# A change to a kernel

A Trainium2 kernel in Tile. Each change is traced through the code before it is run; then its result is given, and at the end why.

## The reference

~~~python
import numpy as np
import jax
import jax.numpy as jnp
def _softmax(x, axis=-1):
    return jax.nn.softmax(x, axis=axis)
def _gelu(x):
    return jax.nn.gelu(x, approximate=True)
def _silu(x):
    return jax.nn.silu(x)
def _sigmoid(x):
    return jax.nn.sigmoid(x)
def _layernorm(x, axis=-1, eps=1e-05):
    m = jnp.mean(x, axis=axis, keepdims=True)
    v = jnp.var(x, axis=axis, keepdims=True)
    return (x - m) / jnp.sqrt(v + eps)
def _scatter_add(tgt, idx, src, axis=0):
    return tgt.at[idx].add(src)
def _segment_sum(src, seg, n):
    return jax.ops.segment_sum(src, seg, n)
kernel_name = 'mk_gnn_ffn_d1_gnn_r8_33d9b1'
def setup_inputs(seed: int=0):
    np.random.seed(seed)
    _w = jnp.asarray
    def _rec_inputs():
        import jax
        import jax.numpy as jnp
        _gk = jax.random.key(seed)
        x = -0.0002117 + 1 * jax.random.normal(jax.random.fold_in(_gk, 1), (6250, 512), jnp.float32)
        _s = jax.random.randint(jax.random.fold_in(_gk, 2), (50000,), 0, 6250, jnp.int32)
        _d = jax.random.randint(jax.random.fold_in(_gk, 3), (50000,), 0, 6250, jnp.int32)
        _loop = jnp.arange(6250, dtype=jnp.int32)
        src = jnp.concatenate([_s, _d, _loop])
        dst = jnp.concatenate([_d, _s, _loop])
        _o = jnp.argsort(dst, stable=True)
        src = src[_o]
        dst = dst[_o]
        return (x, src, dst)
    x, src, dst = _rec_inputs()
    def _L0_gnn_setup():
        import jax, jax.numpy as jnp
        import numpy as np
        N, E, D = (6250, 50000, 512)
        EPS = 1e-05
        key = jax.random.key(seed)
        ks = jax.random.split(key, 5)
        scale = 1.0 / np.sqrt(D)
        x = jax.random.normal(ks[0], (N, D), dtype=jnp.float32)
        edge_index = jax.random.randint(ks[1], (2, E), 0, N, dtype=jnp.int32)
        W_l = jax.random.normal(ks[2], (D, D), dtype=jnp.float32) * scale
        b_l = jnp.zeros((D,), dtype=jnp.float32)
        W_r = jax.random.normal(ks[3], (D, D), dtype=jnp.float32) * scale
        gamma = jnp.ones((D,), dtype=jnp.float32)
        beta = jnp.zeros((D,), dtype=jnp.float32)
        return {'x': x, 'edge_index': edge_index, 'W_l': W_l, 'b_l': b_l, 'W_r': W_r, 'gamma': gamma, 'beta': beta}
    _L0_gnn_all = _L0_gnn_setup()
    _L0_gnn_in = {k: v for k, v in _L0_gnn_all.items() if k in ('W_l', 'b_l', 'W_r', 'gamma', 'beta')}
    del _L0_gnn_all
    def _L0_ffn_setup():
        import jax, jax.numpy as jnp
        import numpy as np
        D, H, E, K = (512, 256, 8, 2)
        EPS = 1e-05
        def _ln(x, g, b):
            m = jnp.mean(x, axis=-1, keepdims=True)
            v = jnp.var(x, axis=-1, keepdims=True)
            return (x - m) * jax.lax.rsqrt(v + EPS) * g + b
        key = jax.random.key(seed)
        ks = jax.random.split(key, 12)
        s = 0.02
        return {'x': jax.random.normal(ks[0], (2, 256, D), jnp.float32), 'Wg1': jax.random.normal(ks[1], (D, 2 * E), jnp.float32) * s, 'bg1': jnp.zeros((2 * E,), jnp.float32), 'Wg2': jax.random.normal(ks[2], (2 * E, E), jnp.float32) * s, 'bg2': jnp.zeros((E,), jnp.float32), 'W1': jax.random.normal(ks[3], (E, D, H), jnp.float32) * s, 'b1': jnp.zeros((E, H), jnp.float32), 'g1': jnp.ones((E, H), jnp.float32), 'be1': jnp.zeros((E, H), jnp.float32), 'W2': jax.random.normal(ks[4], (E, H, H), jnp.float32) * s, 'b2': jnp.zeros((E, H), jnp.float32), 'g2': jnp.ones((E, H), jnp.float32), 'be2': jnp.zeros((E, H), jnp.float32), 'W3': jax.random.normal(ks[5], (E, H, D), jnp.float32) * s, 'b3': jnp.zeros((E, D), jnp.float32)}
    _L0_ffn_all = _L0_ffn_setup()
    _L0_ffn_in = {k: v for k, v in _L0_ffn_all.items() if k in ('Wg1', 'bg1', 'Wg2', 'bg2', 'W1', 'b1', 'g1', 'be1', 'W2', 'b2', 'g2', 'be2', 'W3', 'b3')}
    del _L0_ffn_all
    return {'x': x, 'src': src, 'dst': dst, 'L0_gnn_W_l': _L0_gnn_in['W_l'], 'L0_gnn_b_l': _L0_gnn_in['b_l'], 'L0_gnn_W_r': _L0_gnn_in['W_r'], 'L0_gnn_gamma': _L0_gnn_in['gamma'], 'L0_gnn_beta': _L0_gnn_in['beta'], 'L0_ffn_Wg1': _L0_ffn_in['Wg1'], 'L0_ffn_bg1': _L0_ffn_in['bg1'], 'L0_ffn_Wg2': _L0_ffn_in['Wg2'], 'L0_ffn_bg2': _L0_ffn_in['bg2'], 'L0_ffn_W1': _L0_ffn_in['W1'], 'L0_ffn_b1': _L0_ffn_in['b1'], 'L0_ffn_g1': _L0_ffn_in['g1'], 'L0_ffn_be1': _L0_ffn_in['be1'], 'L0_ffn_W2': _L0_ffn_in['W2'], 'L0_ffn_b2': _L0_ffn_in['b2'], 'L0_ffn_g2': _L0_ffn_in['g2'], 'L0_ffn_be2': _L0_ffn_in['be2'], 'L0_ffn_W3': _L0_ffn_in['W3'], 'L0_ffn_b3': _L0_ffn_in['b3']}
def reference(x, src, dst, L0_gnn_W_l, L0_gnn_b_l, L0_gnn_W_r, L0_gnn_gamma, L0_gnn_beta, L0_ffn_Wg1, L0_ffn_bg1, L0_ffn_Wg2, L0_ffn_bg2, L0_ffn_W1, L0_ffn_b1, L0_ffn_g1, L0_ffn_be1, L0_ffn_W2, L0_ffn_b2, L0_ffn_g2, L0_ffn_be2, L0_ffn_W3, L0_ffn_b3):
    import jax
    import jax.numpy as jnp
    def _L0_gnn_ref(x, edge_index, W_l, b_l, W_r, gamma, beta):
        import jax, jax.numpy as jnp
        import numpy as np
        N, E, D = (6250, 50000, 512)
        EPS = 1e-05
        n = x.shape[0]
        src, dst = (edge_index[0], edge_index[1])
        agg = jax.ops.segment_sum(x[src], dst, num_segments=n)
        cnt = jax.ops.segment_sum(jnp.ones((src.shape[0],), x.dtype), dst, num_segments=n)
        mean_agg = agg / jnp.maximum(cnt, 1.0)[:, None]
        h = mean_agg @ W_l.T + b_l + x @ W_r.T
        mu = jnp.mean(h, axis=0)
        var = jnp.var(h, axis=0)
        h = (h - mu) * jax.lax.rsqrt(var + EPS) * gamma + beta
        return jax.nn.relu(h) + x
    def _L0_ffn_ref(x, Wg1, bg1, Wg2, bg2, W1, b1, g1, be1, W2, b2, g2, be2, W3, b3):
        import jax, jax.numpy as jnp
        import numpy as np
        D, H, E, K = (512, 256, 8, 2)
        EPS = 1e-05
        def _ln(x, g, b):
            m = jnp.mean(x, axis=-1, keepdims=True)
            v = jnp.var(x, axis=-1, keepdims=True)
            return (x - m) * jax.lax.rsqrt(v + EPS) * g + b
        B, S, d = x.shape
        t = x.reshape(-1, d)
        logits = jax.nn.gelu(t @ Wg1 + bg1, approximate=False) @ Wg2 + bg2
        gates_full = jax.nn.softmax(logits, axis=-1)
        topv, topi = jax.lax.top_k(gates_full, K)
        topv = topv / jnp.sum(topv, axis=-1, keepdims=True)
        cw = jnp.sum(jax.nn.one_hot(topi, E, dtype=t.dtype) * topv[..., None], axis=1)
        h = jnp.einsum('td,edh->eth', t, W1) + b1[:, None, :]
        h = jax.nn.gelu(_ln(h, g1[:, None, :], be1[:, None, :]), approximate=False)
        h = jnp.einsum('eth,ehg->etg', h, W2) + b2[:, None, :]
        h = jax.nn.gelu(_ln(h, g2[:, None, :], be2[:, None, :]), approximate=False)
        o = jnp.einsum('eth,eho->eto', h, W3) + b3[:, None, :]
        out = jnp.einsum('te,eto->to', cw, o)
        return out.reshape(B, S, -1)
    edge_index = jnp.stack([src, dst])
    x = x + _L0_gnn_ref(_layernorm(x, axis=-1), edge_index, L0_gnn_W_l, L0_gnn_b_l, L0_gnn_W_r, L0_gnn_gamma, L0_gnn_beta)
    x = x + _L0_ffn_ref(_layernorm(x, axis=-1)[None], L0_ffn_Wg1, L0_ffn_bg1, L0_ffn_Wg2, L0_ffn_bg2, L0_ffn_W1, L0_ffn_b1, L0_ffn_g1, L0_ffn_be1, L0_ffn_W2, L0_ffn_b2, L0_ffn_g2, L0_ffn_be2, L0_ffn_W3, L0_ffn_b3)[0]
    return x
_drawn_inputs = setup_inputs
def setup_inputs(seed=0):
    import zlib
    import numpy as np
    out = dict(_drawn_inputs(seed))
    spreads = {'L0_gnn_b_l': (0.0, 0.8),
     'L0_gnn_gamma': (1.0, 0.2),
     'L0_gnn_beta': (0.0, 0.1),
     'L0_ffn_bg1': (0.0, 0.28),
     'L0_ffn_bg2': (0.0, 0.1),
     'L0_ffn_b1': (0.0, 0.545),
     'L0_ffn_g1': (1.0, 0.6),
     'L0_ffn_be1': (0.0, 0.8),
     'L0_ffn_b2': (0.0, 0.1),
     'L0_ffn_g2': (1.0, 0.6),
     'L0_ffn_be2': (0.0, 0.8),
     'L0_ffn_b3': (0.0, 0.1)}
    factors = {}
    for name, (base, spread) in spreads.items():
        noise = np.random.default_rng([zlib.crc32(name.encode()), seed]).standard_normal(out[name].shape)
        drawn = base * np.exp(spread * noise) if base else spread * noise
        out[name] = jnp.asarray(drawn.astype(out[name].dtype))
    for name, factor in factors.items():
        out[name] = (out[name] * factor).astype(out[name].dtype)
    return out
~~~

## The kernel

This version passes the check below. Parts that the changes do not touch are left out, as marked.

~~~python
from contextlib import ExitStack
import concourse.bass as bass
import concourse.tile as tile
from concourse import mybir
from concourse.bass import ds
from concourse.masks import make_identity
from concourse._compat import with_exitstack
F32 = mybir.dt.float32
I32 = mybir.dt.int32
AF = mybir.ActivationFunctionType
OP = mybir.AluOpType
AX = mybir.AxisListType
PSUM = bass.MemoryType.PSUM
DRAM = bass.MemoryType.DRAM
P = 128
EPS = 1e-5
OOB = 65536.0
def bcast_rows(ap, n):
    return bass.AP(tensor=ap.tensor, offset=ap.offset, ap=[[0, P], [1, n]])
@with_exitstack
def gnn_moe_kernel(ctx: ExitStack, tc: tile.TileContext, x, src, dst, wlT, b_l, wrT, gamma, beta,
                   wg1, bg1, wg2, bg2, w1, b1, g1T, be1T, w2, b2, g2T, be2T, w3, b3, out):
    nc = tc.nc
    N, D = x.shape
    NE = src.shape[0]
    E, _, H = w1.shape
    GH = wg1.shape[1]
    KD = D // P
    KH = H // P
    NT = -(-N // P)
    NP = NT * P
    NC = -(-NE // P)
    NB = -(-NC // P)
    HEAD = NP
    TRASH = HEAD + NB * P
    ROWS = TRASH + P
    W = D + 1
    assert D == 512 and H == 256 and N < OOB and ROWS < OOB
    def rows(t):
        return min(P, N - t * P)
    const = ctx.enter_context(tc.tile_pool(name="const", bufs=1))
    dram = ctx.enter_context(tc.tile_pool(name="dram", bufs=1, space=DRAM))
# ... lines 43 to 48 stand in the diff
    nc.vector.memset(ones, 1.0)
    mhalf = const.tile([P, E], F32, name="mhalf")
    nc.vector.memset(mhalf, -0.5)
    mr = const.tile([P, NT, 2], F32, name="mr")
    bn_a = const.tile([P, D], F32, name="bn_a")
    bn_b = const.tile([P, D], F32, name="bn_b")
    w1s = const.tile([P, KD, E, H], F32, name="w1s")
    def layernorm_stats(pool, src_tile, mv):
        st = pool.tile([P, 6], F32, name="st")
        nc.vector.bn_stats(st, src_tile)
        nc.vector.bn_aggr(mv, st)
        nc.vector.tensor_scalar(mv[:, 1:2], mv[:, 1:2], EPS, None, op0=OP.add)
        nc.gpsimd.tensor_tensor(mv[:, 1:2], mv[:, 1:2], mhalf[:, 0:1], op=OP.pow)
    with ExitStack() as gnn:
        big = gnn.enter_context(tc.tile_pool(name="big", bufs=1))
        edge = gnn.enter_context(tc.tile_pool(name="edge", bufs=1))
        first = ExitStack()
        prep = first.enter_context(tc.tile_pool(name="prep", bufs=1))
        work = first.enter_context(tc.tile_pool(name="rows", bufs=2))
        ps = gnn.enter_context(tc.tile_pool(name="ps", bufs=2, space=PSUM))
        wl = prep.tile([P, KD, D], F32, name="wl")
        wr = big.tile([P, KD, D], F32, name="wr")
        blb = big.tile([P, D], F32, name="blb")
        nc.sync.dma_start(wl, wlT.rearrange("(k p) o -> p k o", p=P))
        zero = prep.tile([P, W], F32, name="zero")
        nc.vector.memset(zero, 0.0)
        agg_v = agg_d.rearrange("(n p) c -> p n c", p=P)
        xn_T = []
        for t in range(NT):
            r = rows(t)
            xt = work.tile([P, D], F32, name="xt", bufs=4)
            if r < P:
                nc.vector.memset(xt, 0.0)
            nc.sync.dma_start(xt[:r], x[t * P:t * P + r, :])
            if t == 2:
                nc.sync.dma_start(wr, wrT.rearrange("(k p) o -> p k o", p=P))
                nc.sync.dma_start(blb, bcast_rows(b_l, D))
            layernorm_stats(work, xt, mr[:, t, :])
            nc.vector.tensor_scalar(xt, xt, mr[:, t, 0:1], mr[:, t, 1:2], op0=OP.subtract, op1=OP.mult)
            pt = ps.tile([P, KD, P], F32, name="pt")
            for k in range(KD):
                nc.tensor.transpose(pt[:, k, :], xt[:, k * P:(k + 1) * P], ident)
            xT = big.tile([P, KD, P], F32, name=f"xT{t}")
            xn_T.append(xT)
            nc.scalar.copy(xT, pt)
            py = ps.tile([P, D], F32, name="py")
            for k in range(KD):
                nc.tensor.matmul(py, xT[:, k, :], wl[:, k, :], start=(k == 0), stop=(k == KD - 1))
            yt = work.tile([P, D], F32, name="yt", bufs=3)
            nc.vector.tensor_copy(yt, py)
            nc.sync.dma_start(y_d[t * P:(t + 1) * P, :], yt)
        dst_i = prep.tile([P, NB, P], I32, name="dst_i")
        src_i = prep.tile([P, NB, P], I32, name="src_i")
        last_i = prep.tile([P, NB], I32, name="last_i")
        nc.vector.memset(dst_i, int(OOB))
        nc.vector.memset(src_i, 0)
        nc.vector.memset(last_i, -1)
        nfull, tail = NE // P, NE % P
        for tl, v in ((dst_i, dst), (src_i, src)):
            g0 = nfull // P
            nc.sync.dma_start(tl[:, :g0, :], v[:g0 * P * P].rearrange("(g p e) -> p g e", p=P, e=P))
            if nfull > g0 * P:
                nc.sync.dma_start(tl[:nfull - g0 * P, g0, :],
                                  v[g0 * P * P:nfull * P].rearrange("(p e) -> p e", e=P))
            if tail:
                q = nfull - g0 * P
                nc.sync.dma_start(tl[q:q + 1, g0, :tail],
                                  v[nfull * P:].rearrange("(p e) -> p e", p=1))
        with nc.allow_non_contiguous_dma(reason="one element of each chunk"):
            for g in range(NB):
                lo = 1 if g == 0 else 0
                hi = min(P, NC - g * P)
                nc.sync.dma_start(last_i[lo:hi, g:g + 1],
                                  bass.AP(tensor=dst.tensor, offset=dst.offset + (g * P + lo) * P - 1,
                                          ap=[[P, hi - lo], [1, 1]]))
        for n0 in range(0, ROWS // P, 19):
            n1 = min(ROWS // P, n0 + 19)
# ... lines 126 to 131 stand in the diff
        nc.vector.tensor_copy(dst_f, dst_i)
        nc.vector.tensor_copy(last_f, last_i)
        desc = prep.tile([P, NB + 1], F32, name="desc")
        ug = prep.tile([P, P], F32, name="ug")
        for g in range(NB):
            nc.vector.tensor_tensor(ug[:, 1:], dst_f[:, g, :P - 1], dst_f[:, g, 1:], op=OP.is_gt)
            nc.vector.tensor_tensor(ug[:, 0:1], last_f[:, g:g + 1], dst_f[:, g, 0:1], op=OP.is_gt)
            nc.vector.tensor_reduce(desc[:, g:g + 1], ug, AX.X, OP.add)
        nc.vector.tensor_reduce(desc[:, NB:], desc[:, :NB], AX.X, OP.add)
        pu = ps.tile([P, 1], F32, name="pt")
        nc.tensor.matmul(pu, ones, desc[:, NB:], start=True, stop=True)
        bad = edge.tile([P, 2], F32, name="bad")
        bad_i = edge.tile([P, 1], I32, name="bad_i")
        nc.vector.tensor_scalar(bad[:, 0:1], pu, 0.5, None, op0=OP.is_gt)
        nc.vector.tensor_scalar(bad[:, 1:2], bad[:, 0:1], OOB, None, op0=OP.mult)
        nc.vector.tensor_copy(bad_i, bad[:, 0:1])
        eq = prep.tile([P, P], F32, name="eq")
        hd = prep.tile([P, 2], F32, name="hd")
        chunk_i = prep.tile([P, NB], I32, name="chunk_i")
        nc.gpsimd.iota(chunk_i, pattern=[[P, NB]], base=HEAD, channel_multiplier=1)
        chunk_f = prep.tile([P, NB], F32, name="chunk_f")
        nc.vector.tensor_copy(chunk_f, chunk_i)
        for g in range(NB):
            nc.vector.tensor_tensor(eq[:, 1:], dst_f[:, g, 1:], dst_f[:, g, :P - 1], op=OP.is_equal)
            nc.vector.tensor_tensor(eq[:, 0:1], dst_f[:, g, 0:1], last_f[:, g:g + 1], op=OP.is_equal)
            nc.vector.scalar_tensor_tensor(idx_f[:, g, 1:], eq[:, 1:], OOB, dst_f[:, g, 1:],
                                           op0=OP.mult, op1=OP.add)
# ... lines 159 to 161 left out
            nc.vector.tensor_scalar(idx_f[:, g, :], idx_f[:, g, :], bad[:, 1:2], None, op0=OP.add)
# ... lines 163 to 165 left out
        scol = edge.tile([P, NB * P], I32, name="scol")
        icol = edge.tile([P, NB * P], I32, name="icol")
        for g in range(NB):
            for a, b in ((src_f, scol), (dst_f, dcol), (idx_f, icol)):
                pc = ps.tile([P, P], F32, name="pt")
                nc.tensor.transpose(pc, a[:, g, :], ident)
                nc.vector.tensor_copy(b[:, g * P:(g + 1) * P], pc)
# ... lines 173 to 176 left out
        work = second.enter_context(tc.tile_pool(name="chunks", bufs=2))
        def z_unit(t):
            pz = ps.tile([P, D], F32, name="py")
            for k in range(KD):
                nc.tensor.matmul(pz, xn_T[t][:, k, :], wr[:, k, :], start=(k == 0), stop=(k == KD - 1))
            nc.vector.tensor_add(xn_T[t].rearrange("p k q -> p (k q)"), pz, blb)
        def same(col):
            p = ps.tile([P, P], F32, name="pt")
            nc.tensor.transpose(p, col.to_broadcast([P, P]), ident)
            return p
        nz = 0
        for c in range(NC):
            xg = work.tile([P, D], F32, name="xg", bufs=6)
            nc.gpsimd.indirect_dma_start(
                out=xg, out_offset=None, in_=y_d[:, :],
                in_offset=bass.IndirectOffsetOnAxis(ap=scol[:, c:c + 1], axis=0))
            pd = same(dcol[:, c:c + 1])
            res = work.tile([P, W], F32, name="res", bufs=4)
            m = work.tile([P, P], F32, name="m", bufs=3)
            nc.vector.tensor_scalar(m, pd, dcol[:, c:c + 1], None, op0=OP.is_equal, op1=OP.add,
                                    accum_out=res[:, D:])
            pa = ps.tile([P, D], F32, name="pa")
            nc.tensor.matmul(pa, m, xg, start=True, stop=True)
            nc.scalar.copy(res[:, :D], pa)
            st = nc.gpsimd.indirect_dma_start(
                out=agg_d[:, :], out_offset=bass.IndirectOffsetOnAxis(ap=icol[:, c:c + 1], axis=0),
                in_=res, in_offset=None, bounds_check=ROWS - 1, oob_is_err=False)
            tc.declare_no_dep(st.ins, group="runs", reason="every row is written by one chunk")
            tc.add_to_no_dep_group("runs", st.ins)
            if (c + 1) * NT >= (nz + 1) * NC and nz < NT:
                z_unit(nz)
                nz += 1
        jrow = edge.tile([P, P], I32, name="jrow")
        nc.gpsimd.iota(jrow, pattern=[[1, P]], base=0, channel_multiplier=-1)
        before = edge.tile([P, P], F32, name="before")
        nc.vector.tensor_copy(before, jrow)
        nc.vector.tensor_scalar(before, before, 0.0, None, op0=OP.is_lt)
        trash_i = edge.tile([P, 1], I32, name="trash_i")
        nc.gpsimd.iota(trash_i, pattern=[[0, 1]], base=TRASH, channel_multiplier=1)
        trash = edge.tile([P, 1], F32, name="trash")
        nc.vector.tensor_copy(trash, trash_i)
        def merged(dcolumn, rows_in, width, cnt_out, pd, pa):
            m = work.tile([P, P], F32, name="m", bufs=3)
            nc.vector.tensor_scalar(m, pd, dcolumn, None, op0=OP.is_equal, op1=OP.add,
# ... lines 221 to 223 left out
            nc.vector.scalar_tensor_tensor(mb, m, 1.0, before, op0=OP.mult, op1=OP.mult,
# ... lines 225 to 227 left out
        for g in range(NB):
# ... lines 229 to 232 left out
            ixi = work.tile([P, 2], I32, name="ixi")
            nc.vector.tensor_scalar(ix[:, 0:1], dc, float(N), None, op0=OP.min)
            pd = same(dc)
            pa = ps.tile([P, D], F32, name="pa")
            junk = work.tile([P, 1], F32, name="junk")
            m, earlier = merged(dc, hrow, W, junk, pd, pa)
            pcnt = ps.tile([P, 1], F32, name="pt")
            nc.tensor.matmul(pcnt, m, hrow[:, D:], start=True, stop=True)
            nc.vector.scalar_tensor_tensor(ix[:, 1:2], earlier[:, 0:1], OOB, dc, op0=OP.mult, op1=OP.add)
            nc.vector.tensor_copy(ixi, ix)
            old = work.tile([P, W], F32, name="old")
            nc.gpsimd.indirect_dma_start(
                out=old, out_offset=None, in_=agg_d[:, :],
                in_offset=bass.IndirectOffsetOnAxis(ap=ixi[:, 0:1], axis=0))
            nc.vector.tensor_add(old[:, :D], old[:, :D], pa)
            nc.vector.tensor_add(old[:, D:], old[:, D:], pcnt)
            nc.gpsimd.indirect_dma_start(
                out=agg_d[:, :], out_offset=bass.IndirectOffsetOnAxis(ap=ixi[:, 1:2], axis=0),
                in_=old, in_offset=None, bounds_check=ROWS - 1, oob_is_err=False)
        flag = nc.values_load(bad_i[0:1, 0:1], skip_runtime_bounds_check_because="it is 0 or 1")
        with tc.If(flag > 0):
            with tc.For_i(0, NC, 1) as i:
                dc = work.tile([P, 1], F32, name="fdc", bufs=1)
                sc = work.tile([P, 1], I32, name="fsc", bufs=1)
                nc.vector.tensor_copy(dc, dcol[:, ds(i, 1)])
                nc.vector.tensor_copy(sc, scol[:, ds(i, 1)])
                xg = work.tile([P, D], F32, name="xg", bufs=6)
                nc.gpsimd.indirect_dma_start(
                    out=xg, out_offset=None, in_=y_d[:, :],
                    in_offset=bass.IndirectOffsetOnAxis(ap=sc[:, 0:1], axis=0))
                pd = same(dc)
                res = work.tile([P, W], F32, name="res", bufs=4)
                pa = ps.tile([P, D], F32, name="pa")
                _, earlier = merged(dc, xg, D, res[:, D:], pd, pa)
                nc.scalar.copy(res[:, :D], pa)
                fx = work.tile([P, 3], F32, name="fx", bufs=1)
                fi = work.tile([P, 1], I32, name="fi", bufs=1)
                nc.vector.tensor_scalar(fx[:, 0:1], earlier[:, 0:1], 0.5, None, op0=OP.is_gt)
                nc.vector.tensor_scalar(fx[:, 1:2], dc, OOB, None, op0=OP.is_ge)
# ... lines 272 to 275 left out
                nc.gpsimd.indirect_dma_start(
                    out=agg_d[:, :], out_offset=bass.IndirectOffsetOnAxis(ap=fi[:, 0:1], axis=0),
                    in_=res, in_offset=None, compute_op=OP.add)
        second.close()
        work = gnn.enter_context(tc.tile_pool(name="nodes", bufs=2))
        shift = work.tile([P, D], F32, name="shift", bufs=1)
        p1 = ps.tile([P, D], F32, name="p1", bufs=1)
        p2 = ps.tile([P, D], F32, name="p2", bufs=1)
        for t in range(NT):
            r = rows(t)
            at = work.tile([P, W], F32, name="at", bufs=3)
            nc.sync.dma_start(at, agg_d[t * P:(t + 1) * P, :])
            rc = work.tile([P, 2], F32, name="rc")
            nc.vector.tensor_scalar(rc[:, 0:1], at[:, D:], 1.0, None, op0=OP.max)
            nc.vector.reciprocal(rc[:, 1:2], rc[:, 0:1])
            nc.vector.scalar_tensor_tensor(at[:, :D], at[:, :D], rc[:, 1:2],
                                           xn_T[t].rearrange("p k q -> p (k q)"),
                                           op0=OP.mult, op1=OP.add)
            if t == 0:
                pm = ps.tile([P, D], F32, name="py")
                nc.tensor.matmul(pm, ones, at[:, :D], start=True, stop=True)
                nc.scalar.mul(shift, pm, 1.0 / P)
            dt = work.tile([P, D], F32, name="dt", bufs=3)
            nc.vector.tensor_sub(dt, at[:, :D], shift)
            sq = work.tile([P, D], F32, name="sq")
            nc.scalar.activation(sq, dt, AF.Square)
            nc.tensor.matmul(p1, ones[:r], dt[:r], start=(t == 0), stop=(t == NT - 1))
            nc.tensor.matmul(p2, ones[:r], sq[:r], start=(t == 0), stop=(t == NT - 1))
            nc.sync.dma_start(d_d[t * P:(t + 1) * P, :], dt)
        gb = work.tile([P, 2, D], F32, name="gb", bufs=1)
        nc.sync.dma_start(gb[:, 0, :], bcast_rows(gamma, D))
        nc.sync.dma_start(gb[:, 1, :], bcast_rows(beta, D))
        mean = work.tile([P, D], F32, name="mean", bufs=1)
        var = work.tile([P, D], F32, name="var", bufs=1)
        nc.scalar.mul(mean, p1, 1.0 / N)
        nc.scalar.mul(var, p2, 1.0 / N)
        nc.vector.tensor_mul(bn_a, mean, mean)
        nc.vector.tensor_sub(var, var, bn_a)
        nc.vector.tensor_scalar(var, var, 0.0, EPS, op0=OP.max, op1=OP.add)
        nc.gpsimd.tensor_tensor(var, var, mhalf[:, 0:1].to_broadcast([P, D]), op=OP.pow)
# ... lines 316 to 322 stand in the diff
    wg1s = wts.tile([P, KD, GH], F32, name="wg1s")
    nc.sync.dma_start(wg1s, wg1.rearrange("(k p) g -> p k g", p=P))
    bg1s = wts.tile([GH, 1], F32, name="bg1s")
    nc.sync.dma_start(bg1s, bg1.rearrange("(p o) -> p o", o=1))
# ... lines 327 to 360 stand in the diff
        if r < P:
            nc.vector.memset(xt, 0.0)
# ... lines 363 to 512 stand in the diff
    from concourse.bass_utils import run_bass_kernel_spmd as run
    a = {k: np.asarray(v) for k, v in inputs.items()}
    E, H = a["L0_ffn_g1"].shape
    def columns(v):
        return v.reshape(E * H // P, P).T
    g, f = "L0_gnn_", "L0_ffn_"
    args = {
        "x": a["x"], "src": a["src"], "dst": a["dst"],
        "wlT": a[g + "W_l"].T, "b_l": a[g + "b_l"], "wrT": a[g + "W_r"].T,
        "gamma": a[g + "gamma"], "beta": a[g + "beta"],
        "wg1": a[f + "Wg1"], "bg1": a[f + "bg1"], "wg2": a[f + "Wg2"], "bg2": a[f + "bg2"],
        "w1": a[f + "W1"], "b1": a[f + "b1"].reshape(-1),
        "g1T": columns(a[f + "g1"]), "be1T": columns(a[f + "be1"]),
        "w2": a[f + "W2"], "b2": a[f + "b2"].reshape(-1),
        "g2T": columns(a[f + "g2"]), "be2T": columns(a[f + "be2"]),
        "w3": a[f + "W3"], "b3": a[f + "b3"],
    }
    nc = bacc.Bacc("TRN2", target_bir_lowering=False, num_devices=1)
    arrays, aps = {}, []
    for name, v in args.items():
        v = np.ascontiguousarray(v)
        arrays[f"in_{name}"] = v
        aps.append(nc.dram_tensor(f"in_{name}", v.shape, mybir.dt.from_np(v.dtype), kind="ExternalInput").ap())
    aps.append(nc.dram_tensor("out_0", a["x"].shape, F32, kind="ExternalOutput").ap())
# ... lines 537 to 540 left out
~~~

## The check

Each version is built for the chip and then run in the instruction-level simulator with its race detector on. The run must end, and the outputs must be finite and agree with the reference within bounds. A version can fail by a data race, a semaphore race, a deadlock, NaN or inf, wrong values, a read of memory that it has not written, or a refusal by the build. The simulator fills memory that was never written with NaN and refuses most reads of bytes that still belong to an earlier tile. Tile gives a tile its slot at its first write; tiles of one tag take their slots in the order in which the code first writes them, while other ready work may be reordered; a deadlock over slots is found when the kernel is built.

## Change 1, to the kernel above

~~~diff
--- before.py
+++ after.py
@@ -43,6 +43,15 @@
     y_d = dram.tile([NP, D], F32, name="y_d")
     agg_d = dram.tile([ROWS, W], F32, name="agg_d")
     d_d = dram.tile([NP, D], F32, name="d_d")
+    NG = 3
+    ends = [-(-NT * q // NG) for q in range(NG + 1)]
+    groups = [list(range(ends[q], ends[q + 1])) for q in range(NG)]
+    GMAX = max(len(g) for g in groups)
+    slots = [(2 * P * len(g) + E * (P - 1)) // P for g in groups]
+    SMAX = max(slots)
+    xs_d = [dram.tile([n * P, D], F32, name=f"xs_d{q}") for q, n in enumerate(slots)]
+    os_d = [dram.tile([n * P, D], F32, name=f"os_d{q}") for q, n in enumerate(slots)]
+    x1_d = dram.tile([NP, D], F32, name="x1_d")
     ident = const.tile([P, P], F32, name="ident")
     make_identity(nc, ident)
     ones = const.tile([P, P], F32, name="ones")
@@ -126,6 +135,11 @@
             nc.sync.dma_start(agg_v[:, n0:n1, :], zero[:, None, :].to_broadcast([P, n1 - n0, W]))
         for k in range(KD):
             nc.sync.dma_start(w1s[:, k], w1[:, k * P:(k + 1) * P, :].rearrange("e p h -> p e h"))
+        for xs in xs_d:
+            xs_v = xs.rearrange("(n p) c -> p n c", p=P)
+            for n0 in range(0, xs_v.shape[1], 20):
+                n1 = min(xs_v.shape[1], n0 + 20)
+                nc.sync.dma_start(xs_v[:, n0:n1, :], zero[:, None, :D].to_broadcast([P, n1 - n0, D]))
         dst_f = prep.tile([P, NB, P], F32, name="dst_f")
         idx_f = prep.tile([P, NB, P], F32, name="idx_f")
         last_f = prep.tile([P, NB], F32, name="last_f")
@@ -316,7 +330,6 @@
         nc.vector.tensor_mul(bn_a, var, gb[:, 0, :])
         nc.vector.tensor_mul(mean, mean, bn_a)
         nc.vector.tensor_sub(bn_b, gb[:, 1, :], mean)
-    GT = 4
     wts = ctx.enter_context(tc.tile_pool(name="wts", bufs=1))
     sb = ctx.enter_context(tc.tile_pool(name="sb", bufs=2))
     ps = ctx.enter_context(tc.tile_pool(name="ps2", bufs=2, space=PSUM))
@@ -327,34 +340,52 @@
     wg2s = wts.tile([GH + 1, E], F32, name="wg2s")
     nc.sync.dma_start(wg2s[:GH], wg2)
     nc.sync.dma_start(wg2s[GH:], bg2.rearrange("(o p) -> o p", o=1))
-    b1s = wts.tile([P, E * H], F32, name="b1s")
-    nc.sync.dma_start(b1s, bcast_rows(b1, E * H))
-    gbe = wts.tile([P, 4, E * KH], F32, name="gbe")
+    gbe = wts.tile([P, E, 4, KH], F32, name="gbe")
     for j, a in enumerate((g1T, be1T, g2T, be2T)):
-        nc.sync.dma_start(gbe[:, j, :], a)
+        nc.sync.dma_start(gbe[:, :, j, :], a.rearrange("p (e k) -> p e k", k=KH))
+    b1s = wts.tile([P, E, H], F32, name="b1s")
+    nc.sync.dma_start(b1s.rearrange("p e h -> p (e h)"), bcast_rows(b1, E * H))
     w2s = wts.tile([P, KH, E, H], F32, name="w2s")
     for k in range(KH):
         nc.sync.dma_start(w2s[:, k], w2[:, k * P:(k + 1) * P, :].rearrange("e p h -> p e h"))
-    b2s = wts.tile([P, E * H], F32, name="b2s")
-    nc.sync.dma_start(b2s, bcast_rows(b2, E * H))
+    b2s = wts.tile([P, E, H], F32, name="b2s")
+    nc.sync.dma_start(b2s.rearrange("p e h -> p (e h)"), bcast_rows(b2, E * H))
     w3s = wts.tile([P, KH, E, D], F32, name="w3s")
     for k in range(KH):
         nc.sync.dma_start(w3s[:, k], w3[:, k * P:(k + 1) * P, :].rearrange("e p o -> p e o"))
-    b3s = wts.tile([E, D], F32, name="b3s")
-    nc.sync.dma_start(b3s, b3)
+    b3s = wts.tile([P, E, D], F32, name="b3s")
+    nc.sync.dma_start(b3s.rearrange("p e o -> p (e o)"),
+                      bcast_rows(b3.rearrange("e o -> (e o)"), E * D))
     order_i = wts.tile([P, E], I32, name="order_i")
     nc.gpsimd.iota(order_i, pattern=[[-1, E]], base=E, channel_multiplier=0)
     order = wts.tile([P, E], F32, name="order")
     nc.vector.tensor_copy(order, order_i)
+    low_i = wts.tile([P, P], I32, name="low_i")
+    nc.gpsimd.iota(low_i, pattern=[[1, P]], base=0, channel_multiplier=-1)
+    lower = wts.tile([P, P], F32, name="lower")
+    nc.vector.tensor_copy(lower, low_i)
+    nc.vector.tensor_scalar(lower, lower, 0.0, None, op0=OP.is_gt)
+    slot_i = wts.tile([P, SMAX], I32, name="slot_i")
+    nc.gpsimd.iota(slot_i, pattern=[[1, SMAX]], base=0, channel_multiplier=0)
+    slot_f = wts.tile([P, SMAX], F32, name="slot_f")
+    nc.vector.tensor_copy(slot_f, slot_i)
+    seg = wts.tile([P, E, GMAX], F32, name="seg")
+    nc.vector.memset(seg, 1.0)
+    nc.vector.memset(seg[:, :, 0:1], 0.0)
+    one8 = wts.tile([P, E], F32, name="one8")
+    nc.vector.memset(one8, 1.0)
+    mr2 = wts.tile([P, NT, 2], F32, name="mr2")
+    nc.vector.tensor_scalar(mr2[:, :, 0], mr[:, :, 1], 1.0, None, op0=OP.add)
+    nc.vector.scalar_tensor_tensor(mr2[:, :, 1], mr[:, :, 0], -1.0, mr[:, :, 1], op0=OP.mult, op1=OP.mult)
     gts = []
     for i in range(2):
-        g = wts.tile([GH + 1, GT * P], F32, name=f"gts{i}")
+        g = wts.tile([GH + 1, P], F32, name=f"gts{i}")
         nc.vector.memset(g, 1.0)
         gts.append(g)
-    groups = [list(range(t, min(NT, t + GT))) for t in range(0, NT, GT)]
-    X1, TT, CW, CWT, HN, HT = {}, {}, {}, {}, {}, {}
-    def stage_in(t):
-        q, j = divmod(t, GT)
+    t2 = wts.tile([P, GMAX, D], F32, name="t2")
+    POS, CW, EXP, PL = {}, {}, {}, {}
+    def stage_in(q, j):
+        t = groups[q][j]
         r = rows(t)
         xt = sb.tile([P, D], F32, name="xt")
         dt = sb.tile([P, D], F32, name="dt")
@@ -363,150 +394,216 @@
         nc.sync.dma_start(xt[:r], x[t * P:t * P + r, :])
         nc.sync.dma_start(dt, d_d[t * P:(t + 1) * P, :])
         nc.gpsimd.tensor_mul(dt, dt, bn_a)
-        nc.gpsimd.tensor_add(dt, dt, bn_b)
-        x1 = sb.tile([P, D], F32, name="x1", bufs=2 * GT)
-        X1[t] = x1
-        nc.vector.tensor_scalar(x1, xt, mr[:, t, 0:1], mr[:, t, 1:2], op0=OP.subtract, op1=OP.mult)
-        nc.vector.scalar_tensor_tensor(x1, dt, 0.0, x1, op0=OP.max, op1=OP.add)
-        nc.vector.tensor_add(x1, x1, xt)
-        mv = sb.tile([P, 2], F32, name="mv")
-        layernorm_stats(sb, x1, mv)
-        nc.vector.tensor_scalar(xt, x1, mv[:, 0:1], mv[:, 1:2], op0=OP.subtract, op1=OP.mult)
+        nc.scalar.activation(xt, xt, AF.Identity, bias=mr2[:, t, 1:2], scale=mr2[:, t, 0:1])
+        nc.vector.tensor_add(dt, dt, bn_b)
+        x1 = sb.tile([P, D], F32, name="x1")
+        nc.vector.scalar_tensor_tensor(x1, dt, 0.0, xt, op0=OP.max, op1=OP.add)
+        nc.sync.dma_start(x1_d[t * P:(t + 1) * P, :], x1)
+        mv = sb.tile([P, 3], F32, name="mv")
+        layernorm_stats(sb, x1, mv[:, 0:2])
+        nc.vector.scalar_tensor_tensor(mv[:, 2:3], mv[:, 0:1], -1.0, mv[:, 1:2], op0=OP.mult, op1=OP.mult)
+        nc.scalar.activation(t2[:, j, :], x1, AF.Identity, bias=mv[:, 2:3], scale=mv[:, 1:2])
         pt = ps.tile([P, KD, P], F32, name="pt")
         for k in range(KD):
-            nc.tensor.transpose(pt[:, k, :], xt[:, k * P:(k + 1) * P], ident)
+            nc.tensor.transpose(pt[:, k, :], t2[:, j, k * P:(k + 1) * P], ident)
+        tt = sb.tile([P, KD, P], F32, name="tt")
+        nc.scalar.copy(tt, pt)
+        pg = ps.tile([GH, P], F32, name="pg", bufs=1)
+        for k in range(KD):
+            nc.tensor.matmul(pg, wg1s[:, k, :], tt[:, k, :], start=(k == 0), stop=(k == KD - 1))
+        g = gts[j % 2]
+        nc.scalar.activation(g[:GH], pg, AF.Gelu, bias=bg1s)
         if j == 0:
-            TT[q] = sb.tile([P, KD, GT * P], F32, name="tt")
-        nc.scalar.copy(TT[q][:, :, j * P:(j + 1) * P], pt)
-    def stage_gate(q):
+            PL[q] = ps.tile([P, GMAX, E], F32, name="pl", bufs=1)
+        nc.tensor.matmul(PL[q][:, j, :], g, wg2s, start=True, stop=True)
+    def stage_route(q):
         n = len(groups[q])
-        pg = ps.tile([GH, GT * P], F32, name="pg", bufs=1)
-        for k in range(KD):
-            nc.tensor.matmul(pg[:, :n * P], wg1s[:, k, :], TT[q][:, k, :n * P],
-                             start=(k == 0), stop=(k == KD - 1))
-        g = gts[q % 2]
-        nc.scalar.activation(g[:GH, :n * P], pg[:, :n * P], AF.Gelu, bias=bg1s)
-        pl = ps.tile([P, GT, E], F32, name="pg", bufs=1)
-        for j in range(n):
-            nc.tensor.matmul(pl[:, j, :], g[:, j * P:(j + 1) * P], wg2s, start=True, stop=True)
-        a = sb.tile([P, GT, E], F32, name="ga")
-        o = sb.tile([P, GT, E], F32, name="go")
-        k = sb.tile([P, GT, E], F32, name="gk")
-        cw = sb.tile([P, GT, E], F32, name="cw")
-        s = sb.tile([P, 4, GT], F32, name="gs")
+        ns = slots[q]
+        pl = PL[q]
+        def small(name, bufs=1):
+            return sb.tile([P, GMAX, E], F32, name=name, bufs=bufs)[:, :n]
+        a, o, m1, m2 = small("ga"), small("go"), small("gm1"), small("gm2")
+        s = sb.tile([P, 4, GMAX], F32, name="gs", bufs=1)
+        cw = wts.tile([P, 2, GMAX], F32, name=f"cw{q}")
         CW[q] = cw
-        a, o, k, cw = a[:, :n], o[:, :n], k[:, :n], cw[:, :n]
         def wide(v):
-            return s[:, v, :n, None].to_broadcast([P, n, E])
+            return v[:, :n, None].to_broadcast([P, n, E])
         ordb = order[:, None, :].to_broadcast([P, n, E])
         nc.vector.tensor_reduce(s[:, 0, :n], pl[:, :n], AX.X, OP.max)
-        nc.vector.tensor_tensor(a, pl[:, :n], wide(0), op=OP.subtract)
+        nc.vector.tensor_tensor(a, pl[:, :n], wide(s[:, 0]), op=OP.subtract)
         nc.scalar.activation(a, a, AF.Exp)
         nc.vector.tensor_reduce(s[:, 0, :n], a, AX.X, OP.add)
         nc.vector.reciprocal(s[:, 1, :n], s[:, 0, :n])
-        nc.vector.tensor_tensor(a, a, wide(1), op=OP.mult)
-        for i in range(2):
+        nc.vector.tensor_tensor(a, a, wide(s[:, 1]), op=OP.mult)
+        for i, m in enumerate((m1, m2)):
             nc.vector.tensor_reduce(s[:, i, :n], a, AX.X, OP.max)
-            nc.vector.tensor_tensor(o, a, wide(i), op=OP.is_equal)
+            nc.vector.tensor_tensor(o, a, wide(s[:, i]), op=OP.is_equal)
             nc.vector.tensor_tensor(o, o, ordb, op=OP.mult)
             nc.vector.tensor_reduce(s[:, 2, :n], o, AX.X, OP.max)
-            nc.vector.tensor_tensor(o, o, wide(2), op=OP.is_equal)
+            nc.vector.tensor_tensor(m, o, wide(s[:, 2]), op=OP.is_equal)
             if i == 0:
-                nc.vector.tensor_tensor(cw, o, wide(0), op=OP.mult)
-                nc.vector.scalar_tensor_tensor(a, o, -2.0, a, op0=OP.mult, op1=OP.add)
-            else:
-                nc.vector.tensor_tensor(k, o, wide(1), op=OP.mult)
-                nc.vector.tensor_add(cw, cw, k)
+                nc.vector.scalar_tensor_tensor(a, m, -2.0, a, op0=OP.mult, op1=OP.add)
         nc.vector.tensor_add(s[:, 2, :n], s[:, 0, :n], s[:, 1, :n])
         nc.vector.reciprocal(s[:, 3, :n], s[:, 2, :n])
-        nc.vector.tensor_tensor(cw, cw, wide(3), op=OP.mult)
-        ct = sb.tile([E, GT * P], F32, name="cwt")
-        CWT[q] = ct
-        pc = ps.tile([E, GT * P], F32, name="pg", bufs=1)
+        for i in range(2):
+            nc.vector.tensor_mul(cw[:, i, :n], s[:, i, :n], s[:, 3, :n])
+        if rows(groups[q][-1]) < P:
+            r = rows(groups[q][-1])
+            nc.vector.tensor_scalar(m1[:, n - 1, :], m1[:, n - 1, :], isrow[:, 0:1], None, op0=OP.mult)
+            nc.vector.tensor_scalar(m2[:, n - 1, :], m2[:, n - 1, :], isrow[:, 0:1], None, op0=OP.mult)
+        m = small("gm")
+        nc.vector.tensor_add(m, m1, m2)
+        pr = ps.tile([P, GMAX, E], F32, name="pm")
+        nc.tensor.matmul(pr[:, :n], lower, m, start=True, stop=True)
+        pc = ps.tile([P, GMAX, E], F32, name="pm")
+        nc.tensor.matmul(pc[:, :n], ones, m, start=True, stop=True)
+        tot = sb.tile([P, E, GMAX], F32, name="tot", bufs=1)
+        inc = sb.tile([P, E, GMAX], F32, name="inc", bufs=1)
+        if n < GMAX:
+            nc.vector.memset(tot, 0.0)
+        nc.vector.tensor_copy(tot[:, :, :n], pc[:, :n].rearrange("p t e -> p e t"))
+        nc.vector.tensor_tensor_scan(inc.rearrange("p e t -> p (e t)"), seg.rearrange("p e t -> p (e t)"),
+                                     tot.rearrange("p e t -> p (e t)"), 0.0, op0=OP.mult, op1=OP.add)
+        te = sb.tile([P, 3, E], F32, name="te", bufs=1)
+        te_i = sb.tile([P, E], I32, name="te_i", bufs=1)
+        nc.vector.tensor_scalar(te_i, inc[:, :, GMAX - 1], float(P - 1), None, op0=OP.add)
+        nc.vector.tensor_scalar(te_i, te_i, 7, None, op0=OP.arith_shift_right)
+        nc.vector.tensor_copy(te[:, 0], te_i)
+        nc.vector.tensor_tensor_scan(te[:, 1], one8, te[:, 0], 0.0, op0=OP.mult, op1=OP.add)
+        nc.vector.tensor_sub(te[:, 2], te[:, 1], te[:, 0])
+        ef = sb.tile([P, SMAX, E - 1], F32, name="ef", bufs=1)
+        nc.vector.tensor_tensor(ef[:, :ns], te[:, 1, None, :E - 1].to_broadcast([P, ns, E - 1]),
+                                slot_f[:, :ns, None].to_broadcast([P, ns, E - 1]), op=OP.is_le)
+        er = sb.tile([P, SMAX], F32, name="er", bufs=1)
+        nc.vector.tensor_reduce(er[:, :ns], ef[:, :ns], AX.X, OP.add)
+        ei = wts.tile([P, SMAX], I32, name=f"ei{q}")
+        nc.vector.tensor_copy(ei[:, :ns], er[:, :ns])
+        EXP[q] = ei
+        nc.vector.tensor_sub(inc, inc, tot)
+        nc.vector.scalar_tensor_tensor(inc, te[:, 2, :, None].to_broadcast([P, E, GMAX]), float(P), inc,
+                                       op0=OP.mult, op1=OP.add)
+        nc.vector.tensor_add(o, pr[:, :n], inc[:, :, :n].rearrange("p e t -> p t e"))
+        pos = wts.tile([P, 2, GMAX], I32, name=f"pos{q}")
+        pf = sb.tile([P, 2, GMAX], F32, name="pf", bufs=1)
+        for i, mm in enumerate((m1, m2)):
+            nc.vector.tensor_mul(a, o, mm)
+            nc.vector.tensor_reduce(pf[:, i, :n], a, AX.X, OP.add)
+        if rows(groups[q][-1]) < P:
+            nc.vector.tensor_scalar(pf[:, :, n - 1], pf[:, :, n - 1], isrow[:, 1:2], None, op0=OP.add)
+        nc.vector.tensor_copy(pos[:, :, :n], pf[:, :, :n])
+        POS[q] = pos
         for j in range(n):
-            nc.tensor.transpose(pc[:, j * P:(j + 1) * P], cw[:, j, :], ident)
-        nc.scalar.copy(ct[:, :n * P], pc[:, :n * P])
-    def normed(t, layer, product, bias):
-        hn = sb.tile([P, E, H], F32, name="hn", bufs=3)
-        HN[t, layer] = hn
-        st = sb.tile([P, E, 6], F32, name="hst")
-        mv = sb.tile([P, E, 2], F32, name="hmv")
-        for e in range(0, E, 2):
-            pm = ps.tile([P, 2, H], F32, name="pm", bufs=3)
-            product(pm, e)
-            nc.vector.tensor_add(hn[:, e:e + 2, :].rearrange("p a h -> p (a h)"),
-                                 pm.rearrange("p a h -> p (a h)"), bias[:, e * H:(e + 2) * H])
-            for f in (e, e + 1):
-                nc.vector.bn_stats(st[:, f, :], hn[:, f, :])
-                nc.vector.bn_aggr(mv[:, f, :], st[:, f, :])
-        rs = sb.tile([P, E], F32, name="hrs")
-        nc.vector.tensor_scalar(rs, mv[:, :, 1], EPS, None, op0=OP.add)
-        nc.gpsimd.tensor_tensor(rs, rs, mhalf, op=OP.pow)
-        for e in range(E):
-            nc.vector.tensor_scalar(hn[:, e, :], hn[:, e, :], mv[:, e, 0:1], rs[:, e:e + 1],
-                                    op0=OP.subtract, op1=OP.mult)
-    def activated(t, layer):
-        hn = HN.pop((t, layer))
-        hT = sb.tile([P, E * KH, P], F32, name="hT")
-        HT[t, layer] = hT
-        flat = hn.rearrange("p e h -> p (e h)")
-        for e0 in range(0, E * KH, 4):
-            pt = ps.tile([P, 4, P], F32, name="pt")
-            for i in range(4):
-                f = e0 + i
-                nc.tensor.transpose(pt[:, i, :], flat[:, f * P:(f + 1) * P], ident)
-            for i in range(4):
-                f = e0 + i
-                nc.scalar.activation(hT[:, f, :], pt[:, i, :], AF.Gelu,
-                                     bias=gbe[:, 2 * layer + 1, f:f + 1],
-                                     scale=gbe[:, 2 * layer, f:f + 1])
-    def stage_1(t):
-        q, j = divmod(t, GT)
-        def product(pm, e):
-            for k in range(KD):
-                nc.tensor.matmul(pm, TT[q][:, k, j * P:(j + 1) * P], w1s[:, k, e:e + 2, :],
-                                 start=(k == 0), stop=(k == KD - 1))
-        normed(t, 0, product, b1s)
-    def stage_2(t):
-        activated(t, 0)
-        hT = HT.pop((t, 0))
-        def product(pm, e):
-            for f in range(2):
-                for k in range(KH):
-                    nc.tensor.matmul(pm[:, f, :], hT[:, (e + f) * KH + k, :], w2s[:, k, e + f, :],
-                                     start=(k == 0), stop=(k == KH - 1))
-        normed(t, 1, product, b2s)
-    def stage_3(t):
-        q, j = divmod(t, GT)
-        activated(t, 1)
-        hT = HT.pop((t, 1))
-        acc = X1.pop(t)
+            for i in range(2):
+                st = nc.gpsimd.indirect_dma_start(
+                    out=xs_d[q][:, :], out_offset=bass.IndirectOffsetOnAxis(ap=pos[:, i, j:j + 1], axis=0),
+                    in_=t2[:, j, :], in_offset=None, bounds_check=ns * P - 1, oob_is_err=False)
+                tc.declare_no_dep(st.ins, group=f"rows{q}", reason="every row is written once")
+                tc.add_to_no_dep_group(f"rows{q}", st.ins)
+    EV, XT, HN = {}, {}, {}
+    def normed(i, layer, pm, bias):
+        hn = sb.tile([P, H], F32, name=f"hn{layer}")
+        nc.vector.tensor_add(hn, pm, bias)
+        st = sb.tile([P, 6], F32, name=f"hst{layer}")
+        mv = sb.tile([P, 3], F32, name=f"hmv{layer}")
+        nc.vector.bn_stats(st, hn)
+        nc.vector.bn_aggr(mv[:, 0:2], st)
+        nc.vector.tensor_scalar(mv[:, 1:2], mv[:, 1:2], EPS, None, op0=OP.add)
+        nc.gpsimd.tensor_tensor(mv[:, 1:2], mv[:, 1:2], mhalf[:, 0:1], op=OP.pow)
+        nc.vector.scalar_tensor_tensor(mv[:, 2:3], mv[:, 0:1], -1.0, mv[:, 1:2], op0=OP.mult, op1=OP.mult)
+        nc.scalar.activation(hn, hn, AF.Identity, bias=mv[:, 2:3], scale=mv[:, 1:2])
+        HN[i, layer] = hn
+    def activated(i, layer):
+        hn = HN.pop((i, layer))
+        gb = EV[i][1]
+        hT = sb.tile([P, KH, P], F32, name=f"hT{layer}")
+        pt = ps.tile([P, KD, P], F32, name="pt")
+        for k in range(KH):
+            nc.tensor.transpose(pt[:, k, :], hn[:, k * P:(k + 1) * P], ident)
+        for k in range(KH):
+            nc.scalar.activation(hT[:, k, :], pt[:, k, :], AF.Gelu,
+                                 bias=gb[:, 2 * layer + 1, k:k + 1], scale=gb[:, 2 * layer, k:k + 1])
+        return hT
+    def stage_1(q, s):
+        xe = sb.tile([P, D], F32, name="xe")
+        nc.sync.dma_start(xe, xs_d[q][s * P:(s + 1) * P, :])
+        e = nc.values_load(EXP[q][0:1, s:s + 1], engines=[mybir.EngineType.PE, mybir.EngineType.DVE],
+                           min_val=0, max_val=E - 1,
+                           skip_runtime_bounds_check_because="a count of at most E - 1 comparisons")
+        gb = sb.tile([P, 4, KH], F32, name="gb", bufs=4)
+        nc.vector.tensor_copy(gb, gbe[:, ds(e, 1)].rearrange("p o j k -> p (o j) k"))
+        EV[q, s] = (e, gb)
+        pt = ps.tile([P, KD, P], F32, name="pt")
+        for k in range(KD):
+            nc.tensor.transpose(pt[:, k, :], xe[:, k * P:(k + 1) * P], ident)
+        xT = sb.tile([P, KD, P], F32, name="xT")
+        nc.scalar.copy(xT, pt)
+        pm = ps.tile([P, H], F32, name="pm")
+        for k in range(KD):
+            nc.tensor.matmul(pm, xT[:, k, :], w1s[:, k, ds(e, 1), :].rearrange("p o h -> p (o h)"),
+                             start=(k == 0), stop=(k == KD - 1))
+        normed((q, s), 0, pm, b1s[:, ds(e, 1), :].rearrange("p o h -> p (o h)"))
+    def stage_2(q, s):
+        hT = activated((q, s), 0)
+        e = EV[q, s][0]
+        pm = ps.tile([P, H], F32, name="pm")
+        for k in range(KH):
+            nc.tensor.matmul(pm, hT[:, k, :], w2s[:, k, ds(e, 1), :].rearrange("p o h -> p (o h)"),
+                             start=(k == 0), stop=(k == KH - 1))
+        normed((q, s), 1, pm, b2s[:, ds(e, 1), :].rearrange("p o h -> p (o h)"))
+    def stage_3(q, s):
+        hT = activated((q, s), 1)
+        e = EV.pop((q, s))[0]
         po = ps.tile([P, D], F32, name="po")
-        nc.tensor.matmul(po, CWT[q][:, j * P:(j + 1) * P], b3s, start=True, stop=True)
-        nc.vector.tensor_add(acc, acc, po)
-        for e in range(E):
-            po = ps.tile([P, D], F32, name="po")
-            for k in range(KH):
-                nc.tensor.matmul(po, hT[:, e * KH + k, :], w3s[:, k, e, :],
-                                 start=(k == 0), stop=(k == KH - 1))
-            nc.vector.scalar_tensor_tensor(acc, po, CW[q][:, j, e:e + 1], acc, op0=OP.mult, op1=OP.add)
+        for k in range(KH):
+            nc.tensor.matmul(po, hT[:, k, :], w3s[:, k, ds(e, 1), :].rearrange("p o h -> p (o h)"),
+                             start=(k == 0), stop=(k == KH - 1))
+        oe = sb.tile([P, D], F32, name="oe")
+        nc.vector.tensor_add(oe, po, b3s[:, ds(e, 1), :].rearrange("p o h -> p (o h)"))
+        nc.sync.dma_start(os_d[q][s * P:(s + 1) * P, :], oe)
+    def combine(q, j):
+        t = groups[q][j]
         r = rows(t)
+        acc = sb.tile([P, D], F32, name="xt")
+        nc.sync.dma_start(acc, x1_d[t * P:(t + 1) * P, :])
+        for i in range(2):
+            ov = sb.tile([P, D], F32, name="dt")
+            nc.gpsimd.indirect_dma_start(
+                out=ov[:r], out_offset=None, in_=os_d[q][:, :],
+                in_offset=bass.IndirectOffsetOnAxis(ap=POS[q][:r, i, j:j + 1], axis=0))
+            nc.vector.scalar_tensor_tensor(acc[:r], ov[:r], CW[q][:r, i, j:j + 1], acc[:r],
+                                           op0=OP.mult, op1=OP.add)
         nc.sync.dma_start(out[t * P:t * P + r, :], acc[:r])
-    def fill(q):
-        if q < len(groups):
-            for t in groups[q]:
-                stage_in(t)
-            stage_gate(q)
-    fill(0)
-    for t in range(NT + 2):
-        if t < NT:
-            stage_1(t)
-        if 0 <= t - 1 < NT:
-            stage_2(t - 1)
-        if 0 <= t - 2 < NT:
-            stage_3(t - 2)
-        if t % GT == 1 and t < NT:
-            fill(t // GT + 1)
+    isrow = wts.tile([P, 2], F32, name="isrow")
+    row_i = wts.tile([P, 1], I32, name="row_i")
+    nc.gpsimd.iota(row_i, pattern=[[0, 1]], base=0, channel_multiplier=1)
+    nc.vector.tensor_copy(isrow[:, 0:1], row_i)
+    nc.vector.tensor_scalar(isrow[:, 0:1], isrow[:, 0:1], float(rows(NT - 1)), None, op0=OP.is_lt)
+    nc.vector.tensor_scalar(isrow[:, 1:2], isrow[:, 0:1], -OOB, OOB, op0=OP.mult, op1=OP.add)
+    def experts(q, others):
+        n = slots[q]
+        done = 0
+        for s in range(n + 2):
+            if s < n:
+                stage_1(q, s)
+            if 0 <= s - 1 < n:
+                stage_2(q, s - 1)
+            if 0 <= s - 2 < n:
+                stage_3(q, s - 2)
+            while done < len(others) and done * n < (s + 1) * len(others):
+                others[done]()
+                done += 1
+    for q in range(NG + 1):
+        before_q = [lambda j=j: combine(q - 2, j) for j in range(len(groups[q - 2]))] if q > 1 else []
+        after_q = []
+        if q < NG:
+            after_q = [lambda j=j: stage_in(q, j) for j in range(len(groups[q]))] + [lambda: stage_route(q)]
+        if q == 0:
+            for f in after_q:
+                f()
+        else:
+            experts(q - 1, after_q + before_q)
+    for j in range(len(groups[-1])):
+        combine(NG - 1, j)
 def kernel(**inputs):
     import numpy as np
     import concourse.bacc as bacc
~~~

### Trace

1. Hunks in order.
 - Hunk 1 adds `groups`, `slots` and the DRAM tiles `xs_d`, `os_d`, `x1_d`.
 - Hunk 2 zero-fills each `xs_d[q]` from `zero`.
 - Hunk 3 drops `GT`.
 - Hunk 4 reshapes `gbe`, `b1s`, `b2s`, `b3s`; adds `lower`, `slot_f`, `seg`, `one8`, `mr2`, `t2`; shrinks `gts`; rewrites `stage_in`.
 - Hunk 5 replaces dense experts by routing (`stage_route`), gathered slots (`stage_1` to `stage_3`), `combine` and a new driver.
 - PSUM tags are now pt, pg, pl, pm, po.

2. Sizes. NT = 49, so `ends` = 0, 17, 33, 49; the groups hold 17, 16, 16 tiles and GMAX = 17. `slots`: (4352+1016)//128 = 41, then (4096+1016)//128 = 39 twice. Can padded segments exceed that? With c_e rows per expert, the sum of ceil(c_e/128)*128 is at most 2*P*n + 8*127 and is a multiple of 128, so the floor holds it.

3. PSUM banks: pt 2 (4*128*4 = 2048 B), pg 1, pl 1 (17*8*4 = 544 B), pm 2, po 2. That is 8 of 8, and the earlier `ps` pool closes with `gnn`. It fits exactly.

4. SBUF bytes per partition.
 - const: 32768 + 4096 + 1024 + 392 + 32, about 38.3 thousand.
 - wts: 8192 + 16384 + 8192 + 32768 + 16384 + 34816 (`t2`) = 116736, plus about 4.6 thousand of small tiles.
 - sb: xt, dt, x1, tt, xe, xT and oe at 4096 each, hn0/hn1 4096, hT0/hT1 4096: 36864, plus about 6.5 thousand.
 - The sum is near 203 thousand against about 212,800. About 10 thousand bytes remain, so space is not the failure.

5. Zero fill. `zero` is in `prep`, still open at that line, and the source is `zero[:, None, :D]`. For 41 slots n0 runs 0, 20, 40; n1 ends at 41. All rows of `xs_d` are written before any slot load, so padding rows are zeros and not NaN.

6. `stage_in` arithmetic. `mr2[...,0]` = rstd+1 and `mr2[...,1]` = -mean*rstd, so Identity yields x + (x-mean)*rstd. Then max(dt,0) is added: x1 as in the reference. Pad rows for t = 48 (r = 106) start from memset 0 and give finite values. `mv[:, 2:3]` holds -mean*rstd before `t2[:, j, :]` is formed.

7. Gate. `g` is [17,128], row 16 stays 1.0 and multiplies `bg2`. Each `PL[q][:, j, :]` matmul is one start-and-stop group in a shared bank. Would a later start destroy earlier columns? The Trainium skill's PSUM page says first_mm clears bits, not data, so finished columns keep their values. `PL` has one buffer; group q+1 writes it in its own first `stage_in`, after route q has been written into the program. No cycle over slots.

8. Top-2. For i = 0, `m1` marks the lowest index at the maximum by way of `order` (8..1). `a` loses 2 there, so i = 1 must choose another expert. `s[:,0]` and `s[:,1]` hold both values; `cw` is their normalised pair. This matches top_k with ties.

9. Positions. `low_i[k,p]` = p-k, so `lower` is 1 for k<p, and matmul gives the exclusive prefix by partition. `pc` gives column totals on all partitions. The scan over (e t) resets where `seg` is 0. For n = 16, `tot` is memset and column 16 carries the total onward; for n = 17 every column is copied. `inc[:, :, 16]` is the expert count. Adding 127 and shifting right by 7 gives the slot count: 1000 gives 1127>>7 = 8. `te_i` is int32 for the shift, with an integer immediate. `te[:,2]` is the exclusive slot start; position = start*128 + preceding tiles + preceding partitions. All are below 2^24, exact in fp32.

10. Slot experts. `ef` counts ends no greater than s among the first 7, so the result lies in 0..7 even for unused trailing slots. `ei[:, :ns]` is wholly written, and s < ns is read. Unused slots compute on zero rows: variance 0 plus EPS, or bias rows, stays finite.

11. Pad rows of tile 48. `isrow[:,0]` masks both one-hots before the totals; `isrow[:,1]` is 65536 for pads, added to `pf`. 65536 exceeds 39*128-1 and is dropped by `oob_is_err=False`. `isrow` is created before the driver calls `stage_route`, so the closure finds it.

12. Scatter and reuse. Do the unordered scatters collide? Ranks are unique per expert and m1, m2 pick different experts, so each row is named once. The no-dependency declaration names only members of `rows{q}`; the zero fill and slot loads are not members, so edges to them remain. `t2` is overwritten by group q+1 while group q's scatters read; those are ordinary tracked reads of a tile, so the write waits.

13. Slot stages. `e` is loaded for PE and DVE. Uses: matmul moving operands on PE; `gb` copy, `b1s`, `b2s`, `b3s` adds on DVE. ScalarE uses only `gb`, a plain tile, so no engine lacks the register. `gb` has 4 buffers and is read at stage_2 and stage_3 of slot s, while slots s+1 and s+2 are opened: 3 live, below 4. At s = 2 the order is stage_1(2), stage_2(1), stage_3(0). `hn0`, `hn1` have two buffers; hn0 of slot s is written in trip s and read in trip s+1 after slot s+1's write. Two live, enough.

14. Operands. `gbe` is DMA-written per j with [P,E,KH] on both sides and a unit last step; column e*2+k agrees with `columns`. Matmul N is 256 or 512, within a bank. In the adds with `pm` or `po` there is one PSUM input and one SBUF input; `o` from `pr` likewise. GpSimd touches only SBUF: `dt`, `mv`, `mhalf`.

15. Driver. q = 0 stages group 0; q = 1 runs experts(0) beside group 1 staging; q = 2 runs experts(1), staging 2, combine 0; q = 3 runs experts(2), combine 1; then combine 2. At s = n-1 the inner loop condition done*n < n*len admits every callback. The lambdas read q late, but are called in the same trip. Every `os_d[q]` row is written by stage_3 before combine q is emitted. `acc` and `ov` share tags xt and dt with `stage_in`; each use ends within its callback, so no slot cycle appears.

16. Weighing. No certain fault was found. The riskiest new access is the slot load of `xs_d` after unordered indirect scatters; it closes on the group holding only `st.ins` of the scatters and the full-tensor `xs_d[q][:, :]` write. The residual risks are builder rules about the shift and about multi-engine register loads. The forecast is a pass.

Verdict before the run: it passes the check (chance of passing: 78 in 100).

### Result

The version passed the check. It also gave the right result on a Trainium2 chip.

## Why change 1 passed

A near version produced NaN or inf:

~~~text
NonfiniteError: xs_d0_15098 has 59392 nan elements, 90.625%
~~~

From that version to this one:

~~~diff
--- before.py
+++ after.py
@@ -44,4 +44,13 @@
     agg_d = dram.tile([ROWS, W], F32, name="agg_d")
     d_d = dram.tile([NP, D], F32, name="d_d")
+    NG = 3
+    ends = [-(-NT * q // NG) for q in range(NG + 1)]
+    groups = [list(range(ends[q], ends[q + 1])) for q in range(NG)]
+    GMAX = max(len(g) for g in groups)
+    slots = [(2 * P * len(g) + E * (P - 1)) // P for g in groups]
+    SMAX = max(slots)
+    xs_d = [dram.tile([n * P, D], F32, name=f"xs_d{q}") for q, n in enumerate(slots)]
+    os_d = [dram.tile([n * P, D], F32, name=f"os_d{q}") for q, n in enumerate(slots)]
+    x1_d = dram.tile([NP, D], F32, name="x1_d")
     ident = const.tile([P, P], F32, name="ident")
     make_identity(nc, ident)
@@ -127,4 +136,9 @@
         for k in range(KD):
             nc.sync.dma_start(w1s[:, k], w1[:, k * P:(k + 1) * P, :].rearrange("e p h -> p e h"))
+        for xs in xs_d:
+            xs_v = xs.rearrange("(n p) c -> p n c", p=P)
+            for n0 in range(0, xs_v.shape[1], 20):
+                n1 = min(xs_v.shape[1], n0 + 20)
+                nc.sync.dma_start(xs_v[:, n0:n1, :], zero[:, None, :D].to_broadcast([P, n1 - n0, D]))
         dst_f = prep.tile([P, NB, P], F32, name="dst_f")
         idx_f = prep.tile([P, NB, P], F32, name="idx_f")
@@ -317,13 +331,4 @@
         nc.vector.tensor_mul(mean, mean, bn_a)
         nc.vector.tensor_sub(bn_b, gb[:, 1, :], mean)
-    NG = 3
-    ends = [-(-NT * q // NG) for q in range(NG + 1)]
-    groups = [list(range(ends[q], ends[q + 1])) for q in range(NG)]
-    GMAX = max(len(g) for g in groups)
-    slots = [(2 * P * len(g) + E * (P - 1)) // P for g in groups]
-    SMAX = max(slots)
-    xs_d = [dram.tile([n * P, D], F32, name=f"xs_d{q}") for q, n in enumerate(slots)]
-    os_d = [dram.tile([n * P, D], F32, name=f"os_d{q}") for q, n in enumerate(slots)]
-    x1_d = dram.tile([NP, D], F32, name="x1_d")
     wts = ctx.enter_context(tc.tile_pool(name="wts", bufs=1))
     sb = ctx.enter_context(tc.tile_pool(name="sb", bufs=2))
~~~

The easiest place to break was the padding of the expert slots. `stage_route` scatters only real rows into `xs_d[q]`, but `stage_1` loads whole slots, `xs_d[q][s * P:(s + 1) * P, :]`. An expert whose count is not a multiple of 128 leaves rows that no scatter writes, and spare trailing slots are left whole.

What keeps it right is the added loop that copies `zero[:, None, :D]` into every `xs_v[:, n0:n1, :]`; for 41 slots it covers 0–20, 20–40 and 40–41. The nine definitions moved to the top so that this loop can name `xs_d` while `zero`, a tile of `prep`, is still open.

The near version differs only in that move and in lacking the fill. Its message fits: 59392 / 0.90625 = 65536 elements, which is 128 × 512, one slot load. 59392 / 512 = 116 rows are NaN and 12 were scattered, so this is likely the partly filled last slot of an expert in group 0; the message names the tensor, not the slot.

The deciding rule, that the simulator fills unwritten memory with NaN, comes from the stated check. The scatter rows stay in range because `slots` is a worst-case bound: 41, 39 and 39.

The trace in hindsight. Step 5 decided it: the fill reaches every row of `xs_d` before any slot load, and step 10 drew the consequence, "finite". Step 16 ranked the scatter order as riskier; the near run shows the padding was what broke.

- Step 1, hunk 4 "rewrites `stage_in`": that hunk changes only its signature and first index lines; the body is rewritten in hunk 5.
- Step 4, "about 4.6 thousand of small tiles": the printed small `wts` tiles come to 5276 bytes, and the small `sb` tiles, given as "about 6.5 thousand", come to 6000; the sum still leaves nearly 10 thousand.
- Step 14, "Matmul N is 256 or 512": true of the expert products only; the gate has 128 and 8, and `pr` and `pc` up to 17 × 8 = 136.
- Step 14, "GpSimd touches only SBUF: `dt`, `mv`, `mhalf`": it also reads `bn_a`, writes the iota tiles, and its indirect DMAs reach `xs_d` and `os_d` in DRAM.

The pass settles step 16's doubts about the integer shift and the two-engine register load.

To carry over. When a change scatters rows into padded fixed-size blocks and later loads whole blocks, check that something writes the padding rows and the unused blocks before the first load.
